# A change to a kernel

A Trainium2 kernel in raw Bass. Each change is traced through the code before it is run; then its result is given, and at the end why.

## The inputs

From the reference program:

~~~python
kernel_name = 'mk_adj_resnorm_d4_adj_r2_8dc669'
~~~

The reference program's inputs, by name, type and shape:

~~~text
x: float32 [32, 256, 256]
adj: float32 [32, 256, 256]
nodemask: bool [32, 256]
L0_gnn_W: float32 [256, 512]
L1_gnn_W1: float32 [256, 256]
L1_gnn_b1: float32 [256]
L1_gnn_W2: float32 [256, 256]
L1_gnn_b2: float32 [256]
L1_gnn_W3: float32 [256, 256]
L1_gnn_b3: float32 [256]
L2_gnn_W_qkv: float32 [256, 1536]
L2_gnn_W_out: float32 [512, 256]
L2_gnn_b_out: float32 [256]
L3_gnn_W_qk: float32 [128, 256]
L3_gnn_W_v: float32 [256, 256]
~~~

## The kernel

This version passes the check below. Parts that the changes do not touch are left out, as marked.

~~~python
from contextlib import ExitStack
import numpy as np
import concourse.bass as bass
from concourse import mybir
F32 = mybir.dt.float32
F32R = mybir.dt.float32r
ALU = mybir.AluOpType
ACT = mybir.ActivationFunctionType
AX = mybir.AxisListType
def graph_blocks_kernel(nc, x_d, adj_d, nodemask, xT_d, adjT_d, w0_d, w123_d, L1_b1, L1_b2, L1_b3, wqkv_d, wout_d,
                        L2_bout, w3_d, out):
    G, N, F = out.shape
    P = 128
    NT = N // P
    FT = F // P
    D = 64
    HEADS = wout_d.shape[0] * wout_d.shape[1] // D
    PAIRS = HEADS // 2
    INNER = HEADS * D
    LN_EPS, DEG_EPS = 1e-5, 1e-6
    MIX = 0.33
    ADJS = 4
    QK_SCALE = D ** -0.5
    BIG = 2.0 ** 100
    L3C = 2 * D + F
    HALF = 16
# ... lines 27 to 29 left out
    with ctx:
        def sb(name, shape, dt=F32):
            return ctx.enter_context(nc.sbuf_tensor(name, shape, dt))
        def sem(name):
            return ctx.enter_context(nc.semaphore(name))
        def sems(name, n=2):
            return [sem(f"{name}_{i}") for i in range(n)]
# ... lines 37 to 47 left out
        w0 = [sb(f"w0_{s}", [P, FT, 2 * F], F32R) for s in "hl"]
# ... lines 49 to 109 left out
        early_sup, early_hidT = ([o[:, 2 * i:2 * i + 2] for o in oT] for i in range(2))
        def fT_of(g):
            return x3T if g == 1 else fT
        def sup_of(g):
            return early_sup if g == 1 else sup
        def hid_of(g):
            return x3_pre if g == 1 else hid
        def hidT_of(g):
            return early_hidT if g == 1 else hidT
        bn = sb("bn", [P, 4, NT, 6])
        mv = sb("mv", [P, 4, NT, 2])
        rstd = sb("rstd", [P, 4, NT])
        psum = ctx.enter_context(nc.psum_tensor("psum", [P, 8, 512], F32))
        SUP0 = 0
        SELF = 2
        AGG = 3
        X1T = 2
        GCN = 5
        X2T = 3
        VALUES = 6
        Y = 4
        X3T = 4
        PROJ3 = 0
        ADJK = 4
        GATE_ROW = 5
        GATE_COL = 5
        SUP = (5, 4, 1)
        HID = (1, 5)
        QK = (3, 6, 1, 0)
        SCORES = (2, 6, 4, 0)
        PROBT = ((6, 1), (7, 6), (2, 3), (5, 0))
        PV = (6, 7, 1, 0)
        MASK = 0
        def bank(n):
            return psum[:, n]
        def bank2(n):
            return psum[:, n:n + 2]
        def halves(ap):
            return ap.rearrange("p (a b) -> p a b", a=2)
        dma_w0, dma_w123 = sems("dma_w0"), sems("dma_w123", 3)
        (dma_mask, dma_w3, dma_wqkv, dma_wout, dma_biases) = (
            sem(n) for n in ("dma_mask", "dma_w3", "dma_wqkv", "dma_wout", "dma_biases"))
        dma_x, dma_adj, dma_mask_row, dma_out = (sems(n) for n in ("dma_x", "dma_adj", "dma_mask_row", "dma_out"))
        dma_xT, dma_adjT = sems("dma_xT"), sems("dma_adjT")
        pool_const, pool_ident = sem("pool_const"), sem("pool_ident")
        pool_var, pool_rstd = sems("pool_var", 4), sems("pool_rstd", 4)
        (pe_mask, pe_w0, pe_w3, pe_xT, pe_adjT, pe_sup0, pe_self, pe_agg, pe_x1T, pe_gcn, pe_x2T, pe_v,
         pe_qk, pe_scores, pe_probT, pe_pv, pe_y, pe_x3T, pe_proj3, pe_adjk, pe_gate_row, pe_gate_col) = (
            sem(n) for n in ("pe_mask", "pe_w0", "pe_w3", "pe_xT", "pe_adjT", "pe_sup0", "pe_self", "pe_agg",
                             "pe_x1T", "pe_gcn", "pe_x2T", "pe_v", "pe_qk", "pe_scores", "pe_probT", "pe_pv",
                             "pe_y", "pe_x3T", "pe_proj3", "pe_adjk", "pe_gate_row", "pe_gate_col"))
        pe_sup, pe_hid = sems("pe_sup", 3), sems("pe_hid")
        (act_w, act_mask, act_mask_fp, act_xT, act_adjT, act_deg, act_exp_adj, act_minus_big, act_sup0, act_self,
         act_x1T, act_x2T, act_v, act_qk, act_exp, act_probT, act_oT, act_x3T, act_qkv3, act_gate_exp,
         act_gate_col) = (
# ... lines 165 to 180 left out
        def once(g):
            return min(g + 1, G)
        def nth(g, p):
            return min(PAIRS * g + p + 1, PAIRS * G)
        def nth2(g, p, i):
            return min(2 * (PAIRS * g + p) + i + 1, 2 * PAIRS * G)
        def live(g):
            return 0 <= g < G
        def loaded(g):
            return 16 * (g // 2 + 1)
        def reuse(eng, semaphore, n):
            if n > 0:
                eng.wait_ge(semaphore, n)
        W0, W1, W2, W3TH, W_QKV, W_OUT, W_LAST = 1, 3, 4, 5, 6, 8, 9
        BIAS_DMAS = 4
        FIRST, LAST = 5, G + 1
# ... lines 197 to 199 left out
            def fetch(dst, src, g, semaphore):
                sp.dma_start(dst[:, g % 2], src[bass.ds(g, 1)].rearrange("g p n f -> (g p) n f")) \
                    .then_inc(semaphore[g % 2], 16)
            def load_x(g):
                fetch(xT_sb, xT_d, g, dma_xT)
            def load_adjT(g):
                fetch(adjT_sb, adjT_d, g, dma_adjT)
            def load_adj(g):
                fetch(adj_sb, adj_d, g, dma_adj)
            def load_nodes(g):
                fetch(x_sb, x_d, g, dma_x)
                sp.dma_start(mask_row[:, g % 2], nodemask[bass.ds(g, 1)].broadcast_to([P, N])) \
                    .then_inc(dma_mask_row[g % 2], 16)
            def load_rest(g):
                load_adjT(g)
                load_adj(g)
                load_nodes(g)
# ... lines 217 to 226 left out
            def store(g):
                b = g % 2
                sp.wait_ge(dve_y, once(g))
                sp.dma_start(out_d[bass.ds(g, 1)].rearrange("g p n f -> (g p) n f"), y_sb[:, b]) \
                    .then_inc(dma_out[b], 16)
            sp.dma_start(mask_all_u8[:, :], nodemask).then_inc(dma_mask, 16)
            load_x(0)
            def load_w0(half):
                sp.dma_start(w0_raw[:, :, (1 - half) * F:(2 - half) * F], w0_d[half]).then_inc(dma_w0[half], 16)
            def load_w123(i):
                sp.dma_start(w123_raw[:, i], w123_d[i]).then_inc(dma_w123[i], 16)
# ... lines 238 to 286 left out
            def slot(s):
                norm_rstd(3, s - 4)
                norm_rstd(1, s)
                norm_rstd(2, s - 2)
                norm_rstd(0, s + 1)
            def first_graphs():
                norm_rstd(0, 0)
                norm_rstd(0, 1)
                norm_rstd(1, 0)
                norm_rstd(0, 2)
                norm_rstd(1, 1)
                norm_rstd(1, 2)
                norm_rstd(2, 0)
                norm_rstd(0, 3)
                norm_rstd(2, 1)
                norm_rstd(1, 3)
                norm_rstd(0, 4)
                norm_rstd(3, 0)
                norm_rstd(1, 4)
                norm_rstd(2, 2)
                norm_rstd(0, 5)
            def last_graphs():
                norm_rstd(3, G - 3)
                norm_rstd(2, G - 1)
                norm_rstd(3, G - 2)
                norm_rstd(3, G - 1)
# ... lines 313 to 317 left out
        def _(act):
            def copy(dst, src, scale=1.0):
                return nc.scalar.activation(dst, src, ACT.Copy, scale=scale)
            def weight_hi(dst, src):
                return copy(dst, src).then_inc(act_w, 1)
            def w0_hi(half):
                act.wait_ge(dma_w0[half], 16)
                cols = slice((1 - half) * F, (2 - half) * F)
                weight_hi(w0[0][:, :, cols], w0_raw[:, :, cols])
            def w123_hi(i):
                act.wait_ge(dma_w123[i], 16)
                weight_hi(w123[0][:, i], w123_raw[:, i])
            def wqkv_hi(k):
                act.wait_ge(dma_wqkv, 16)
                weight_hi(wqkv[0][:, k].rearrange("p i (h d) -> p i h d", d=D),
                          wqkv_raw[:, k].rearrange("p (h i d) -> p i h d", i=3, d=D))
            def wout_hi():
                act.wait_ge(dma_wout, 16)
                weight_hi(wout[0][:, :, :], wout_raw[:, :, :])
            def w3_hi():
                act.wait_ge(dma_w3, 16)
                weight_hi(w3[0][:, :, :], w3_raw[:, :, :])
            def masks():
                act.wait_ge(dma_mask, 16)
                copy(mask_all[:, :], mask_all_u8[:, :]).then_inc(act_mask_fp, 1)
                act.wait_ge(pe_mask, 1)
                copy(mask_col[:, :, :], bank(MASK)[:, 0:NT * G].rearrange("p (t g) -> p t g", t=NT))
                copy(big_col[:, :, :], bank(MASK)[:, 0:NT * G].rearrange("p (t g) -> p t g", t=NT), scale=BIG) \
                    .then_inc(act_mask, 1)
            def x_hi(g):
                if not live(g):
                    return
                act.wait_ge(dma_xT[g % 2], loaded(g))
                copy(fT_of(g)[0][:, :, :], xT_sb[:, g % 2]).then_inc(act_xT, 1)
            def adj_hi(g):
                if not live(g):
                    return
                act.wait_ge(dma_adjT[g % 2], loaded(g))
                copy(adjT[0][:, g % ADJS], adjT_sb[:, g % 2]).then_inc(act_adjT, 1)
            def degrees(g):
                if not live(g):
                    return
                act.wait_ge(dma_adj[g % 2], loaded(g))
                reuse(act, dve_rdeg, once(g - 1))
                for t in range(NT):
                    last = nc.scalar.activation(adj_junk[:, t], adj_sb[:, g % 2, t], ACT.Copy,
                                                accum_out=deg[:, t:t + 1])
                last.then_inc(act_deg, 1)
            def adj_exp(g):
                if not live(g):
                    return
                act.wait_ge(dma_adj[g % 2], loaded(g))
                reuse(act, dve_extra, once(g - 1))
                nc.scalar.activation(exp_adj[:, :, :], adj_sb[:, g % 2], ACT.Exp, scale=-1.0) \
                    .then_inc(act_exp_adj, 1)
            def mask_bias(g):
                if not live(g):
                    return
                act.wait_ge(dma_mask_row[g % 2], loaded(g))
                if g == 0:
                    act.wait_ge(act_mask, 1)
                for t in range(NT):
                    last = nc.scalar.activation(minus_big[:, g % 2, t], mask_row[:, g % 2], ACT.Copy,
                                                bias=-BIG, scale=big_col[:, t, g:g + 1])
                last.then_inc(act_minus_big, 1)
            def sup0_hi(g):
                if not live(g):
                    return
                if g == 1:
                    act.wait_ge(pe_sup0, once(g))
                elif g == 2:
                    act.wait_ge(pe_sup0, once(g))
                else:
                    reuse(act, pe_gcn, once(g - 1))
                    act.wait_ge(pe_sup0, once(g))
                copy(sup_of(g)[0][:, :, :], halves(bank(SUP0))).then_inc(act_sup0, 1)
            def self_copy(g):
                if not live(g):
                    return
                act.wait_ge(pe_self, once(g))
                reuse(act, dve_agg, once(g - 1))
                copy(self_part[:, :, :], halves(bank(SELF))).then_inc(act_self, 1)
            def x1_hi(g):
                if not live(g):
                    return
                act.wait_ge(pe_x1T, once(g))
                copy(fT_of(g)[0][:, :, :], halves(bank(X1T))).then_inc(act_x1T, 1)
            def sup_hi(layer, g):
                if not live(g):
                    return
                act.wait_ge(pe_sup[layer], once(g))
                copy(sup_of(g)[0][:, :, :], halves(bank(SUP[layer]))).then_inc(act_sup[layer], 1)
            def hidden(layer, g):
                if not live(g):
                    return
                if g == 0 and layer == 0:
                    act.wait_ge(dma_biases, 16 * BIAS_DMAS)
                act.wait_ge(pe_hid[layer], once(g))
                for h in range(FT):
                    last = nc.scalar.activation(hid_of(g)[:, h], bank(HID[layer])[:, h * N:(h + 1) * N], ACT.Relu,
                                                bias=(b1_col, b2_col)[layer][:, h:h + 1])
                last.then_inc(act_hid[layer], 1)
            def hidden_hi(layer, g):
                if not live(g):
                    return
                act.wait_ge(act_hid[layer], once(g))
                copy(hidT_of(g)[0][:, :, :], hid_of(g)[:, :, :]).then_inc(act_hid_hi[layer], 1)
            def x2_hi(g):
                if not live(g):
                    return
                act.wait_ge(pe_x2T, once(g))
                copy(x2T[0][:, :, :], halves(bank(X2T))).then_inc(act_x2T, 1)
            def values(g):
                if not live(g):
                    return
                act.wait_ge(pe_v, once(g))
                copy(v_sb[:, :, :], bank2(VALUES), scale=MIX).then_inc(act_v, 1)
            def qk_hi(g, p):
                if not live(g):
                    return
                act.wait_ge(pe_qk, nth(g, p))
                if p == 2:
                    act.wait_ge(pe_scores, nth(g, p - 2))
                copy(qkT[0][:, p % 2], halves(bank(QK[p]))).then_inc(act_qk, 1)
            def exps(g, p, i):
                if not live(g):
                    return
                act.wait_ge(dve_scores, nth2(g, p, i))
                for h in range(2):
                    last = nc.scalar.activation(prob[:, p % 2, i, h], prob[:, p % 2, i, h], ACT.Exp,
                                                bias=shift[:, p % 2, h, i:i + 1], scale=-1.0,
                                                accum_out=psum_exp[:, p % 2, h, i:i + 1])
                last.then_inc(act_exp, 1)
            def probs_t(g, p, h):
                if not live(g):
                    return
                act.wait_ge(pe_probT, nth2(g, p, h))
                copy(probT[:, p % 2, h], halves(bank(PROBT[p][h]))).then_inc(act_probT, 1)
            def out_hi(g, p):
                if not live(g):
                    return
                act.wait_ge(pe_pv, nth(g, p))
                copy(oT[0][:, p], bank(PV[p])[:, 0:N]).then_inc(act_oT, 1)
            def x3_hi(g):
                if not live(g):
                    return
                act.wait_ge(pe_x3T, once(g))
                copy(x3T[0][:, :, :], halves(bank(X3T))).then_inc(act_x3T, 1)
            def tail_qkv(g):
                if not live(g):
                    return
                act.wait_ge(pe_proj3, once(g))
                copy(qkv3[:, :, :], bank2(PROJ3)[:, :, 0:L3C]).then_inc(act_qkv3, 1)
            def gate_exps(g):
                if not live(g):
                    return
                act.wait_ge(dve_gate_shift, once(g))
                nc.scalar.activation(gate_exp[:, :], bank(GATE_ROW)[0:1, 0:N], ACT.Exp, bias=gate_shift[:, :],
                                     scale=-1.0, accum_out=gate_sum[:, :]).then_inc(act_gate_exp, 1)
            def gate_column(g):
                if not live(g):
                    return
                act.wait_ge(pe_gate_col, once(g))
                copy(gate_col[:, :], bank(GATE_COL)[:, 0:NT]).then_inc(act_gate_col, 1)
            def slot(s):
                probs_t(s - 3, 2, 0)
# ... lines 484 to 500 left out
                adj_exp(s)
                exps(s - 2, 1, 1)
                mask_bias(s - 1)
                adj_hi(s)
                sup_hi(2, s - 1)
                sup0_hi(s)
                values(s - 2)
                self_copy(s)
                qk_hi(s - 2, 3)
                gate_column(s - 4)
                probs_t(s - 2, 0, 0)
                probs_t(s - 2, 0, 1)
                probs_t(s - 2, 1, 0)
                probs_t(s - 2, 1, 1)
# ... lines 515 to 527 left out
            def first_graphs():
                x_hi(0)
                w0_hi(0)
                w0_hi(1)
                adj_hi(0)
                sup0_hi(0)
                x_hi(1)
                degrees(0)
                self_copy(0)
                mask_bias(0)
                adj_exp(0)
                adj_hi(1)
                w123_hi(0)
                w123_hi(1)
                sup0_hi(1)
# ... lines 543 to 562 left out
                mask_bias(1)
                sup_hi(0, 1)
                x2_hi(0)
                hidden(0, 1)
                hidden_hi(0, 1)
                sup0_hi(2)
                adj_exp(2)
                qk_hi(0, 0)
                qk_hi(0, 1)
                self_copy(2)
                sup_hi(1, 1)
                exps(0, 0, 0)
                exps(0, 0, 1)
                exps(0, 1, 0)
                exps(0, 1, 1)
                qk_hi(0, 2)
# ... lines 579 to 614 left out
                adj_exp(3)
                exps(1, 1, 0)
                hidden_hi(1, 2)
                degrees(3)
                degrees(4)
                exps(1, 1, 1)
                self_copy(3)
                sup_hi(2, 2)
                sup0_hi(3)
                values(1)
                qk_hi(1, 3)
                probs_t(1, 0, 0)
                probs_t(1, 0, 1)
                probs_t(1, 1, 0)
                probs_t(1, 1, 1)
                exps(1, 2, 0)
# ... lines 631 to 655 left out
                exps(2, 0, 1)
                exps(2, 1, 0)
                exps(2, 1, 1)
                qk_hi(2, 2)
                hidden(1, 3)
                hidden_hi(1, 3)
                self_copy(4)
                adj_exp(4)
                sup_hi(2, 3)
                mask_bias(3)
                sup0_hi(4)
                values(2)
                qk_hi(2, 3)
                gate_column(0)
                probs_t(2, 0, 0)
                probs_t(2, 0, 1)
                x2_hi(3)
                probs_t(2, 1, 0)
# ... lines 674 to 732 left out
        def _(dve):
            V_ = nc.vector
            def f32(ap):
                return ap.bitcast(F32)
            def lo(dst, src, hi_part):
                return V_.tensor_tensor(dst, src, f32(hi_part), ALU.subtract)
            def weight_lo(dst, src, hi_part, number, last=True):
                dve.wait_ge(act_w, number)
                step = lo(dst, src, hi_part)
                if last:
                    step.then_inc(dve_w, 1)
            def wqkv_lo(k):
                for i in range(3):
                    weight_lo(wqkv[1][:, k, i].rearrange("p (h d) -> p h d", d=D),
                              wqkv_raw[:, k].rearrange("p (h i d) -> p i h d", i=3, d=D)[:, i],
                              wqkv[0][:, k, i].rearrange("p (h d) -> p h d", d=D), W_QKV + k, last=i == 2)
            def w0_lo(half):
                cols = slice((1 - half) * F, (2 - half) * F)
                weight_lo(w0[1][:, :, cols], w0_raw[:, :, cols], w0[0][:, :, cols], W0 + half)
            def w123_lo(i):
                weight_lo(w123[1][:, i], w123_raw[:, i], w123[0][:, i], W1 + i)
            def wout_lo():
                weight_lo(wout[1][:, :, :], wout_raw[:, :, :], wout[0][:, :, :], W_OUT)
            def w3_lo():
                weight_lo(w3[1][:, :, :], w3_raw[:, :, :], w3[0][:, :, :], W_LAST)
            def norm_sums(k, src):
                for t in range(NT):
                    last = V_.bn_stats(out=bn[:, k, t], in_=src[:, t])
                last.then_inc(dve_bn[k], 1)
# ... lines 762 to 773 left out
            def norm_mean(k, g):
                if not live(g):
                    return
                dve.wait_ge(dve_bn[k], once(g))
                for t in range(NT):
                    last = V_.bn_aggr(out=mv[:, k, t], in_=bn[:, k, t])
                last.then_inc(dve_mv[k], 1)
            def norm_apply(k, g):
# ... lines 782 to 789 left out
                for t in range(NT):
                    last = V_.tensor_scalar(dst[:, t], src[:, t], mv[:, k, t, 0:1], rstd[:, k, t:t + 1],
                                            ALU.subtract, ALU.mult)
                last.then_inc(dve_y if k == 3 else dve_x[k], 1)
            def x_lo(g):
                if not live(g):
                    return
                dve.wait_ge(act_xT, once(g))
                lo(fT_of(g)[1][:, :, :], xT_sb[:, g % 2], fT_of(g)[0][:, :, :]).then_inc(dve_xT, 1)
            def adj_lo(g):
                if not live(g):
                    return
                dve.wait_ge(act_adjT, once(g))
                lo(adjT[1][:, g % ADJS], adjT_sb[:, g % 2], adjT[0][:, g % ADJS]).then_inc(dve_adjT, 1)
            def degrees(g):
                if not live(g):
                    return
                dve.wait_ge(act_deg, once(g))
                V_.tensor_scalar(rdeg[:, :], deg[:, :], DEG_EPS, None, ALU.max).then_inc(dve_deg, 1)
                dve.wait_ge(dve_deg, once(g))
                V_.reciprocal(rdeg[:, :], rdeg[:, :]).then_inc(dve_rdeg, 1)
            def adj_sum(g):
                if not live(g):
                    return
                dve.wait_ge(act_exp_adj, once(g))
                V_.tensor_tensor(exp_adj[:, :, :], exp_adj[:, :, :], adj_sb[:, g % 2], ALU.add) \
                    .then_inc(dve_adj_sum, 1)
# ... lines 817 to 827 left out
                                                   op0=ALU.mult, op1=ALU.mult)
                last.then_inc(dve_extra, 1)
            def sup0_lo(g):
                if not live(g):
                    return
                dve.wait_ge(act_sup0, once(g))
                lo(sup_of(g)[1][:, :, :], halves(bank(SUP0)), sup_of(g)[0][:, :, :]).then_inc(dve_sup0, 1)
            def aggregate(g):
                if not live(g):
                    return
                dve.wait_ge(pe_agg, once(g))
                dve.wait_ge(act_self, once(g))
                dve.wait_ge(dve_rdeg, once(g))
                for t in range(NT):
                    last = V_.scalar_tensor_tensor(out=x1_pre[:, t], in0=bank(AGG)[:, t * F:(t + 1) * F],
                                                   scalar=rdeg[:, t:t + 1], in1=self_part[:, t],
                                                   op0=ALU.mult, op1=ALU.add)
                last.then_inc(dve_agg, 1)
            def relu_residual(g):
                if not live(g):
                    return
                dve.wait_ge(dma_x[g % 2], loaded(g))
                dve.wait_ge(dve_agg, once(g))
                V_.scalar_tensor_tensor(out=x1_pre[:, :, :], in0=x1_pre[:, :, :], scalar=0.0, in1=x_sb[:, g % 2],
                                        op0=ALU.max, op1=ALU.add).then_inc(dve_x1_pre, 1)
            def bias_sum(dst, src, row):
                return V_.tensor_tensor(dst, src, row[:, :].unsqueeze(1).broadcast_to([P, NT, F]), ALU.add)
            def x1_bias(g):
                if not live(g):
                    return
                if g == 0:
                    dve.wait_ge(dma_biases, 16 * BIAS_DMAS)
                bias_sum(x1_b3[:, :, :], x1[:, :, :], b3_row).then_inc(dve_x1_b3, 1)
            def x2_bias(g):
                if not live(g):
                    return
                bias_sum(x2_bout[:, g % 2], x2[:, :, :], bout_row).then_inc(dve_x2_bout, 1)
            def x1_lo(g):
                if not live(g):
                    return
                dve.wait_ge(act_x1T, once(g))
                lo(fT_of(g)[1][:, :, :], halves(bank(X1T)), fT_of(g)[0][:, :, :]).then_inc(dve_x1T, 1)
            def sup_lo(layer, g):
                if not live(g):
                    return
                dve.wait_ge(act_sup[layer], once(g))
                lo(sup_of(g)[1][:, :, :], halves(bank(SUP[layer])), sup_of(g)[0][:, :, :]).then_inc(dve_sup[layer], 1)
            def hidden_lo(layer, g):
                if not live(g):
                    return
                dve.wait_ge(act_hid_hi[layer], once(g))
                lo(hidT_of(g)[1][:, :, :], hid_of(g)[:, :, :], hidT_of(g)[0][:, :, :]).then_inc(dve_hid[layer], 1)
            def gcn_out(g):
                if not live(g):
                    return
                dve.wait_ge(pe_gcn, once(g))
                V_.tensor_tensor(x2_pre[:, :, :], halves(bank(GCN)), x1_b3[:, :, :], ALU.add) \
                    .then_inc(dve_x2_pre, 1)
            def x2_lo(g):
                if not live(g):
                    return
                dve.wait_ge(act_x2T, once(g))
                lo(x2T[1][:, :, :], halves(bank(X2T)), x2T[0][:, :, :]).then_inc(dve_x2T, 1)
            def qk_lo(g, p):
                if not live(g):
                    return
                dve.wait_ge(act_qk, nth(g, p))
                lo(qkT[1][:, p % 2], halves(bank(QK[p])), qkT[0][:, p % 2]).then_inc(dve_qk, 1)
# ... lines 896 to 906 left out
            def recip_sums(g, p):
                if not live(g):
                    return
                dve.wait_ge(act_exp, nth2(g, p, 1))
                dve.wait_ge(act_exp, nth2(g, p, 0))
                V_.reciprocal(rsum[:, p % 2], psum_exp[:, p % 2]).then_inc(dve_rsum, 1)
# ... lines 913 to 922 left out
            def out_lo(g, p):
                if not live(g):
                    return
                dve.wait_ge(act_oT, nth(g, p))
                lo(oT[1][:, p], bank(PV[p])[:, 0:N], oT[0][:, p]).then_inc(dve_oT, 1)
            def attention_out(g):
                if not live(g):
                    return
                dve.wait_ge(pe_y, once(g))
                dve.wait_ge(dve_x2_bout, once(g))
                V_.tensor_tensor(x3_pre[:, :, :], halves(bank(Y)), x2_bout[:, g % 2], ALU.add) \
                    .then_inc(dve_x3_pre, 1)
            def x3_lo(g):
                if not live(g):
                    return
                dve.wait_ge(act_x3T, once(g))
                lo(x3T[1][:, :, :], halves(bank(X3T)), x3T[0][:, :, :]).then_inc(dve_x3T, 1)
# ... lines 940 to 956 left out
            def gate_maximum(g):
                if not live(g):
                    return
                dve.wait_ge(pe_gate_row, once(g))
                V_.tensor_reduce(gate_shift[:, :], bank(GATE_ROW)[0:1, 0:N], AX.X, ALU.min).then_inc(dve_gate_shift, 1)
# ... lines 962 to 1328 left out
        def _(pe):
            mm = nc.tensor.matmul
            HI, LO = 0, 1
            ALL = ((0, 0), (0, 1), (1, 0))
            LEFT_LATE = (((0, 0), (0, 1)), ((1, 0),))
            RIGHT_LATE = (((0, 0), (1, 0)), ((0, 1),))
            def product(dst, terms, passes=ALL, opens=True, closes=True):
                steps = [(left[a], right[b]) for left, right in terms for a, b in passes]
                for n, (left, right) in enumerate(steps):
                    last = mm(dst, left, right, start=opens and n == 0, stop=closes and n == len(steps) - 1)
                return last
            def cut(parts, *index):
                return [a[index] for a in parts]
            A = slice(None)
            def block_of(i, size=P):
                return slice(i * size, (i + 1) * size)
            def transpose_tiles(dst, src):
                for r in range(2):
                    for t in range(2):
                        last = nc.tensor.transpose(dst[:, r * N + t * P:r * N + (t + 1) * P],
                                                   src[:, t, block_of(r)], ident[:, :])
                return last
            def keep_busy(free_bank, count):
                for _ in range(count):
                    nc.tensor.transpose(bank(free_bank)[:, 0:P], ident[:, :], ident[:, :])
            def nodes_product(dst, left, right, part, late=LEFT_LATE):
                for t in range(NT):
                    last = product(dst[:, t * F:(t + 1) * F],
                                   [(cut(left, A, k, block_of(t)), cut(right, A, k)) for k in range(FT)],
                                   late[part], opens=part == HI and t == 0, closes=part == LO and t == NT - 1)
                return last
            def weights(g, number):
                if g == 0:
                    pe.wait_ge(dve_w, number)
            def mask_columns():
                pe.wait_ge(act_mask_fp, 1)
                for t in range(NT):
                    last = nc.tensor.transpose(bank(MASK)[:, t * G:(t + 1) * G], mask_all[:, block_of(t)],
                                               ident[0:G, 0:G])
                last.then_inc(pe_mask, 1)
            def support0(g, part):
                if not live(g):
                    return
                if part == HI:
                    weights(g, W0)
                    reuse(pe, act_oT, nth(g - 3, 3))
                    pe.wait_ge(act_xT, once(g))
                    reuse(pe, dve_oT, nth(g - 3, 3))
                else:
                    pe.wait_ge(dve_xT, once(g))
                last = nodes_product(bank(SUP0), fT_of(g), [w[:, :, F:2 * F] for w in w0], part)
                if part == LO:
                    last.then_inc(pe_sup0, 1)
            def self_product(g):
                if not live(g):
                    return
                weights(g, W0 + 1)
                if g == 2:
                    reuse(pe, act_x1T, once(g - 1))
                    reuse(pe, dve_x1T, once(g - 1))
                    pe.wait_ge(dve_xT, once(g))
                else:
                    pe.wait_ge(dve_xT, once(g))
                    reuse(pe, act_self, once(g - 1))
                for part in (HI, LO):
                    last = nodes_product(bank(SELF), fT_of(g), [w[:, :, 0:F] for w in w0], part)
                last.then_inc(pe_self, 1)
            def aggregate(g, part):
                if not live(g):
                    return
                if part == HI:
                    pe.wait_ge(act_sup0, once(g))
                    pe.wait_ge(dve_adjT, once(g))
                    pe.wait_ge(act_adjT, once(g))
                    reuse(pe, dve_scores, nth2(g - 2, 0, 1))
                else:
                    pe.wait_ge(dve_sup0, once(g))
                last = nodes_product(bank(AGG), [a[:, g % ADJS] for a in adjT], sup_of(g), part, RIGHT_LATE)
                if part == LO:
                    last.then_inc(pe_agg, 1)
            def x1_transpose(g):
                if not live(g):
                    return
                if g == 0:
                    pe.wait_ge(act_self, once(g + 1))
                    pe.wait_ge(dve_x[0], once(g))
                else:
                    pe.wait_ge(dve_x[0], once(g))
                transpose_tiles(bank(X1T), x1).then_inc(pe_x1T, 1)
            def support(layer, g, part):
                if not live(g):
                    return
                if part == HI:
                    weights(g, W1 + layer)
                    if layer == 2:
                        reuse(pe, dve_qk, nth(g - 1, layer))
                    if layer == 0:
                        pe.wait_ge(act_x1T, once(g))
                        reuse(pe, dve_x2_pre, once(g - 1))
                    if layer == 1:
                        pe.wait_ge(act_hid_hi[0], once(g))
                    if layer == 2:
                        pe.wait_ge(act_hid_hi[1], once(g))
                else:
                    if layer == 0:
                        pe.wait_ge(dve_x1T, once(g))
                    if layer == 1:
                        pe.wait_ge(dve_hid[0], once(g))
                    if layer == 2:
                        pe.wait_ge(dve_hid[1], once(g))
                last = nodes_product(bank(SUP[layer]), hidT_of(g) if layer else fT_of(g), [w[:, layer] for w in w123], part)
                if part == LO:
                    last.then_inc(pe_sup[layer], 1)
            def hidden(layer, g, part):
                if not live(g):
                    return
                if part == HI:
                    pe.wait_ge(act_sup[layer], once(g))
                    pe.wait_ge(dve_adjT, once(g))
                    if layer == 0:
                        reuse(pe, act_qkv3, once(g - 3))
                else:
                    pe.wait_ge(dve_sup[layer], once(g))
                last = nodes_product(bank(HID[layer]), sup_of(g), [a[:, g % ADJS] for a in adjT], part)
                if part == LO:
                    last.then_inc(pe_hid[layer], 1)
            def gcn_out(g, part):
                if not live(g):
                    return
                if part == HI:
                    pe.wait_ge(act_sup[2], once(g))
                else:
                    pe.wait_ge(dve_sup[2], once(g))
                last = nodes_product(bank(GCN), [a[:, g % ADJS] for a in adjT], sup_of(g), part, RIGHT_LATE)
                if part == LO:
                    last.then_inc(pe_gcn, 1)
            def x2_transpose(g):
                if not live(g):
                    return
                pe.wait_ge(dve_x[1], once(g))
                transpose_tiles(bank(X2T), x2).then_inc(pe_x2T, 1)
            def values(g, part):
                if not live(g):
                    return
                if part == HI:
                    weights(g, W_QKV + 1)
                    if g == 31:
                        pe.wait_ge(act_probT, nth2(g, 1, 1))
                        pe.wait_ge(act_x2T, once(g))
                    else:
                        pe.wait_ge(act_x2T, once(g))
                        pe.wait_ge(dve_scores, nth2(g, 1, 1))
                else:
                    pe.wait_ge(dve_x2T, once(g))
                for t in range(NT):
                    last = product(bank(VALUES + t), [(cut(x2T, A, k, block_of(t)), cut(wqkv, A, k, 2)) for k in range(FT)],
                                   LEFT_LATE[part], opens=part == HI, closes=part == LO)
                if part == LO:
                    last.then_inc(pe_v, 1)
            def qk(g, p):
                if not live(g):
                    return
                weights(g, W_QKV + 1)
                if (p, g) == (2, 31):
                    reuse(pe, act_qkv3, once(g - 2))
                    pe.wait_ge(dve_x2T, once(g))
                else:
                    pe.wait_ge(dve_x2T, once(g))
                    if p == 1:
                        reuse(pe, dve_oT, nth(g - 1, p - 1))
                    if p == 2:
                        reuse(pe, act_oT, nth(g - 1, p))
                        reuse(pe, dve_oT, nth(g - 1, p))
                    if p == 0:
                        pe.wait_ge(act_x2T, once(g))
                for i in range(2):
                    last = product(bank(QK[p])[:, i * N:(i + 1) * N],
                                   [(cut(wqkv, A, k, i, block_of(p)), cut(x2T, A, k)) for k in range(FT)])
                last.then_inc(pe_qk, 1)
            def scores(g, p):
                if not live(g):
                    return
                if (p, g) == (0, 0):
                    pe.wait_ge(act_self, once(g + 2))
                    pe.wait_ge(dve_qk, nth(g, 0))
                else:
# ... lines 1515 to 1519 left out
                    if p == 3:
                        pe.wait_ge(act_probT, nth2(g, p - 3, 1))
                    if p == 2:
                        reuse(pe, act_gate_col, once(g - 2))
# ... lines 1524 to 1532 left out
            def probs_t(g, p, h):
                if not live(g):
                    return
                if (p, h, g) == (0, 0, 31):
                    pe.wait_ge(dve_prob, nth2(g, 0, 0))
                else:
                    pe.wait_ge(dve_prob, nth2(g, p, h))
                    if p == 1 and h == 1:
                        pe.wait_ge(act_probT, nth2(g, p - 1, 0))
                    if p == 2 and h == 1:
                        pe.wait_ge(act_qk, nth(g + 1, p - 2))
                        pe.wait_ge(dve_qk, nth(g + 1, p - 2))
                    if p == 0 and h == 0:
                        pe.wait_ge(act_v, once(g))
                    if p == 3 and h == 1:
                        reuse(pe, act_qkv3, once(g - 1))
                transpose_tiles(bank(PROBT[p][h]), prob[:, p % 2, :, h]).then_inc(pe_probT, 1)
            def attend(g, p):
                if not live(g):
                    return
                if (p, g) == (2, 30):
                    pe.wait_ge(act_qk, nth(g + 1, 2))
                    pe.wait_ge(act_probT, nth2(g, 2, 1))
                    pe.wait_ge(act_probT, nth2(g, 2, 0))
                    pe.wait_ge(dve_qk, nth(g + 1, 2))
                    pe.wait_ge(act_v, once(g))
# ... lines 1559 to 1571 left out
            def project_out(g, part):
                if not live(g):
                    return
                if part == HI:
                    weights(g, W_OUT)
                    pe.wait_ge(dve_oT, nth(g, 2))
                    pe.wait_ge(dve_oT, nth(g, 1))
                    pe.wait_ge(dve_oT, nth(g, 0))
                else:
                    pe.wait_ge(dve_oT, nth(g, 3))
                for t in range(NT):
                    last = product(bank(Y)[:, t * F:(t + 1) * F],
                                   [(cut(oT, A, p, block_of(t)), cut(wout, A, p)) for p in ((0, 1, 2), (3,))[part]],
                                   opens=part == HI and t == 0, closes=part == LO and t == NT - 1)
                if part == LO:
                    last.then_inc(pe_y, 1)
            def x3_transpose(g):
                if not live(g):
                    return
                pe.wait_ge(dve_scores, nth2(g + 1, 2, 1))
                pe.wait_ge(dve_x[2], once(g))
                transpose_tiles(bank(X3T), x3).then_inc(pe_x3T, 1)
            def tail_project(g, part):
                if not live(g):
                    return
                if part == HI:
                    weights(g, W_LAST)
                    pe.wait_ge(act_x3T, once(g))
                    pe.wait_ge(dve_scores, nth2(g + 1, 3, 1))
                else:
                    pe.wait_ge(dve_x3T, once(g))
                for t in range(NT):
                    last = product(bank(PROJ3 + t)[:, 0:L3C],
                                   [(cut(x3T, A, k, block_of(t)), cut(w3, A, k)) for k in range(FT)],
                                   LEFT_LATE[part], opens=part == HI, closes=part == LO)
                if part == LO:
                    last.then_inc(pe_proj3, 1)
# ... lines 1609 to 1629 left out
            def gate_column(g):
                if not live(g):
                    return
                pe.wait_ge(dve_gate_prob, once(g))
                pe.wait_ge(act_gate_exp, once(g))
                pe.wait_ge(dve_x2_pre, once(g + 3))
                for t in range(NT):
                    last = nc.tensor.transpose(bank(GATE_COL)[:, t:t + 1], gate_prob[:, block_of(t)], one[:, :])
                last.then_inc(pe_gate_col, 1)
            def slot(s):
# ... lines 1640 to 1648 left out
                attend(s - 4, 2)
                attend(s - 4, 3)
                gate_row(s - 5)
                support(1, s - 2, HI)
                support(1, s - 2, LO)
                qk(s - 3, 2)
                support0(s - 1, HI)
                hidden(1, s - 2, HI)
                hidden(1, s - 2, LO)
                support0(s - 1, LO)
                self_product(s - 1)
                project_out(s - 4, HI)
                project_out(s - 4, LO)
                support(2, s - 2, HI)
                support(2, s - 2, LO)
                values(s - 3, HI)
                gcn_out(s - 2, HI)
# ... lines 1666 to 1683 left out
                tail_project(s - 4, HI)
                support(0, s - 1, HI)
                support(0, s - 1, LO)
                tail_project(s - 4, LO)
                qk(s - 2, 1)
            def first_graphs():
                support0(0, HI)
                support0(0, LO)
                self_product(0)
                aggregate(0, HI)
                aggregate(0, LO)
                support0(1, HI)
                support0(1, LO)
                self_product(1)
                keep_busy(7, 4)
                aggregate(1, HI)
                x1_transpose(0)
                keep_busy(7, 3)
                support(0, 0, HI)
                support(0, 0, LO)
# ... lines 1704 to 1707 left out
                support(1, 0, HI)
                support(1, 0, LO)
                keep_busy(7, 4)
                hidden(1, 0, HI)
                hidden(1, 0, LO)
                x1_transpose(1)
                support0(2, HI)
                support(2, 0, HI)
                support(2, 0, LO)
                keep_busy(7, 3)
                gcn_out(0, HI)
                gcn_out(0, LO)
                support0(2, LO)
                self_product(2)
                support(0, 1, HI)
                support(0, 1, LO)
                x2_transpose(0)
                hidden(0, 1, HI)
                hidden(0, 1, LO)
                qk(0, 0)
# ... lines 1728 to 1768 left out
                support(1, 2, HI)
                support(1, 2, LO)
                qk(1, 2)
                hidden(1, 2, HI)
                hidden(1, 2, LO)
                project_out(0, HI)
                support0(3, HI)
                project_out(0, LO)
                self_product(3)
                support(2, 2, HI)
                support(2, 2, LO)
                values(1, HI)
                gcn_out(2, HI)
                support0(3, LO)
                gcn_out(2, LO)
                values(1, LO)
                aggregate(3, HI)
                aggregate(3, LO)
                qk(1, 3)
                probs_t(1, 0, 0)
# ... lines 1789 to 1904 left out
_INS = ["x", "adj", "nodemask", "xT", "adjT", "w0", "w123", "L1_gnn_b1", "L1_gnn_b2", "L1_gnn_b3", "wqkv", "wout",
        "L2_gnn_b_out", "w3"]
def kernel(**inputs):
# ... lines 1908 to 1911 left out
    def by_partition(a):
        return a.reshape(a.shape[:-2] + (-1, 128, a.shape[-1])).swapaxes(-3, -2)
# ... lines 1914 to 1917 left out
    w0 = inputs["L0_gnn_W"]
# ... lines 1919 to 1925 left out
    for name in _INS:
        a = _np.ascontiguousarray(inputs[name])
        arrays[f"in_{name}"] = a
        args.append(nc.dram_tensor(f"in_{name}", a.shape, _mybir.dt.from_np(a.dtype), kind="ExternalInput").ap())
    args.append(nc.dram_tensor("out_0", out_shape, F32, kind="ExternalOutput").ap())
# ... lines 1931 to 1934 left out
~~~

## The check

Each version is built for the chip and then run in the instruction-level simulator with its race detector on. The run must end, and the outputs must be finite and agree with the reference within bounds. A version can fail by a data race, a semaphore race, a deadlock, NaN or inf, wrong values, a read of memory that it has not written, or a refusal by the build. The simulator fills memory that was never written with NaN and refuses most reads of bytes that still belong to an earlier tile. The race detector takes semaphore waits and drains, with what follows from them, as order. Queue order serves between TensorE's matmuls and transposes, except in the row-tile case below; on another engine it does not order a compute instruction's write after an earlier compute instruction's read, whatever the distance. It also counts as data races, when nothing orders them, two engines on one PSUM bank and 32-partition quadrant, reads included; two matmuls from different row tiles of one tiling mode into one bank and quadrant; and two Pool instructions in which different Q7 cores both read or both write the same 16 partitions, the cores being counted from each operand's start partition. A wait on an engine's compute instruction covers its earlier compute instructions. Most reads of SBUF or PSUM bytes last written under another tensor's name are refused, padding included.

## Change 1, to the kernel above

~~~diff
--- before.py
+++ after.py
@@ -120,8 +120,8 @@
         mv = sb("mv", [P, 4, NT, 2])
         rstd = sb("rstd", [P, 4, NT])
         psum = ctx.enter_context(nc.psum_tensor("psum", [P, 8, 512], F32))
-        SUP0 = 0
-        SELF = 2
+        FRONT = (0, 2)
+        OWN, SUPPORT = 0, 1
         AGG = 3
         X1T = 2
         GCN = 5
@@ -144,6 +144,8 @@
             return psum[:, n]
         def bank2(n):
             return psum[:, n:n + 2]
+        def front(part):
+            return psum[:, FRONT[0]:FRONT[1] + 1:FRONT[1] - FRONT[0], part * F:(part + 1) * F]
         def halves(ap):
             return ap.rearrange("p (a b) -> p a b", a=2)
         dma_w0, dma_w123 = sems("dma_w0"), sems("dma_w123", 3)
@@ -153,9 +155,9 @@
         dma_xT, dma_adjT = sems("dma_xT"), sems("dma_adjT")
         pool_const, pool_ident = sem("pool_const"), sem("pool_ident")
         pool_var, pool_rstd = sems("pool_var", 4), sems("pool_rstd", 4)
-        (pe_mask, pe_w0, pe_w3, pe_xT, pe_adjT, pe_sup0, pe_self, pe_agg, pe_x1T, pe_gcn, pe_x2T, pe_v,
+        (pe_mask, pe_w0, pe_w3, pe_xT, pe_adjT, pe_front, pe_agg, pe_x1T, pe_gcn, pe_x2T, pe_v,
          pe_qk, pe_scores, pe_probT, pe_pv, pe_y, pe_x3T, pe_proj3, pe_adjk, pe_gate_row, pe_gate_col) = (
-            sem(n) for n in ("pe_mask", "pe_w0", "pe_w3", "pe_xT", "pe_adjT", "pe_sup0", "pe_self", "pe_agg",
+            sem(n) for n in ("pe_mask", "pe_w0", "pe_w3", "pe_xT", "pe_adjT", "pe_front", "pe_agg",
                              "pe_x1T", "pe_gcn", "pe_x2T", "pe_v", "pe_qk", "pe_scores", "pe_probT", "pe_pv",
                              "pe_y", "pe_x3T", "pe_proj3", "pe_adjk", "pe_gate_row", "pe_gate_col"))
         pe_sup, pe_hid = sems("pe_sup", 3), sems("pe_hid")
@@ -384,19 +386,19 @@
                 if not live(g):
                     return
                 if g == 1:
-                    act.wait_ge(pe_sup0, once(g))
+                    act.wait_ge(pe_front, once(g))
                 elif g == 2:
-                    act.wait_ge(pe_sup0, once(g))
+                    act.wait_ge(pe_front, once(g))
                 else:
                     reuse(act, pe_gcn, once(g - 1))
-                    act.wait_ge(pe_sup0, once(g))
-                copy(sup_of(g)[0][:, :, :], halves(bank(SUP0))).then_inc(act_sup0, 1)
+                    act.wait_ge(pe_front, once(g))
+                copy(sup_of(g)[0][:, :, :], front(SUPPORT)).then_inc(act_sup0, 1)
             def self_copy(g):
                 if not live(g):
                     return
-                act.wait_ge(pe_self, once(g))
+                act.wait_ge(pe_front, once(g))
                 reuse(act, dve_agg, once(g - 1))
-                copy(self_part[:, :, :], halves(bank(SELF))).then_inc(act_self, 1)
+                copy(self_part[:, :, :], front(OWN)).then_inc(act_self, 1)
             def x1_hi(g):
                 if not live(g):
                     return
@@ -504,8 +506,8 @@
                 adj_hi(s)
                 sup_hi(2, s - 1)
                 sup0_hi(s)
+                self_copy(s)
                 values(s - 2)
-                self_copy(s)
                 qk_hi(s - 2, 3)
                 gate_column(s - 4)
                 probs_t(s - 2, 0, 0)
@@ -531,9 +533,9 @@
                 w0_hi(1)
                 adj_hi(0)
                 sup0_hi(0)
+                self_copy(0)
                 x_hi(1)
                 degrees(0)
-                self_copy(0)
                 mask_bias(0)
                 adj_exp(0)
                 adj_hi(1)
@@ -566,10 +568,10 @@
                 hidden(0, 1)
                 hidden_hi(0, 1)
                 sup0_hi(2)
+                self_copy(2)
                 adj_exp(2)
                 qk_hi(0, 0)
                 qk_hi(0, 1)
-                self_copy(2)
                 sup_hi(1, 1)
                 exps(0, 0, 0)
                 exps(0, 0, 1)
@@ -618,9 +620,9 @@
                 degrees(3)
                 degrees(4)
                 exps(1, 1, 1)
-                self_copy(3)
                 sup_hi(2, 2)
                 sup0_hi(3)
+                self_copy(3)
                 values(1)
                 qk_hi(1, 3)
                 probs_t(1, 0, 0)
@@ -659,11 +661,11 @@
                 qk_hi(2, 2)
                 hidden(1, 3)
                 hidden_hi(1, 3)
-                self_copy(4)
                 adj_exp(4)
                 sup_hi(2, 3)
                 mask_bias(3)
                 sup0_hi(4)
+                self_copy(4)
                 values(2)
                 qk_hi(2, 3)
                 gate_column(0)
@@ -831,7 +833,8 @@
                 if not live(g):
                     return
                 dve.wait_ge(act_sup0, once(g))
-                lo(sup_of(g)[1][:, :, :], halves(bank(SUP0)), sup_of(g)[0][:, :, :]).then_inc(dve_sup0, 1)
+                dve.wait_ge(act_self, once(g))
+                lo(sup_of(g)[1][:, :, :], front(SUPPORT), sup_of(g)[0][:, :, :]).then_inc(dve_sup0, 1)
             def aggregate(g):
                 if not live(g):
                     return
@@ -1366,33 +1369,28 @@
                     last = nc.tensor.transpose(bank(MASK)[:, t * G:(t + 1) * G], mask_all[:, block_of(t)],
                                                ident[0:G, 0:G])
                 last.then_inc(pe_mask, 1)
-            def support0(g, part):
+            def front_product(g, part):
                 if not live(g):
                     return
                 if part == HI:
-                    weights(g, W0)
+                    weights(g, W0 + 1)
                     reuse(pe, act_oT, nth(g - 3, 3))
                     pe.wait_ge(act_xT, once(g))
                     reuse(pe, dve_oT, nth(g - 3, 3))
+                    reuse(pe, act_self, once(g - 1))
+                    if g == 2:
+                        reuse(pe, act_x1T, once(g - 1))
+                        reuse(pe, dve_x1T, once(g - 1))
+                    else:
+                        reuse(pe, dve_scores, nth2(g - 2, 0, 1))
                 else:
                     pe.wait_ge(dve_xT, once(g))
-                last = nodes_product(bank(SUP0), fT_of(g), [w[:, :, F:2 * F] for w in w0], part)
+                x = fT_of(g)
+                for t in range(NT):
+                    last = product(bank(FRONT[t]), [(cut(x, A, k, block_of(t)), cut(w0, A, k)) for k in range(FT)],
+                                   LEFT_LATE[part], opens=part == HI, closes=part == LO)
                 if part == LO:
-                    last.then_inc(pe_sup0, 1)
-            def self_product(g):
-                if not live(g):
-                    return
-                weights(g, W0 + 1)
-                if g == 2:
-                    reuse(pe, act_x1T, once(g - 1))
-                    reuse(pe, dve_x1T, once(g - 1))
-                    pe.wait_ge(dve_xT, once(g))
-                else:
-                    pe.wait_ge(dve_xT, once(g))
-                    reuse(pe, act_self, once(g - 1))
-                for part in (HI, LO):
-                    last = nodes_product(bank(SELF), fT_of(g), [w[:, :, 0:F] for w in w0], part)
-                last.then_inc(pe_self, 1)
+                    last.then_inc(pe_front, 1)
             def aggregate(g, part):
                 if not live(g):
                     return
@@ -1501,6 +1499,8 @@
                         reuse(pe, dve_oT, nth(g - 1, p))
                     if p == 0:
                         pe.wait_ge(act_x2T, once(g))
+                    if p == 3:
+                        pe.wait_ge(act_self, once(g + 2))
                 for i in range(2):
                     last = product(bank(QK[p])[:, i * N:(i + 1) * N],
                                    [(cut(wqkv, A, k, i, block_of(p)), cut(x2T, A, k)) for k in range(FT)])
@@ -1652,11 +1652,10 @@
                 support(1, s - 2, HI)
                 support(1, s - 2, LO)
                 qk(s - 3, 2)
-                support0(s - 1, HI)
+                front_product(s - 1, HI)
                 hidden(1, s - 2, HI)
                 hidden(1, s - 2, LO)
-                support0(s - 1, LO)
-                self_product(s - 1)
+                front_product(s - 1, LO)
                 project_out(s - 4, HI)
                 project_out(s - 4, LO)
                 support(2, s - 2, HI)
@@ -1687,14 +1686,12 @@
                 tail_project(s - 4, LO)
                 qk(s - 2, 1)
             def first_graphs():
-                support0(0, HI)
-                support0(0, LO)
-                self_product(0)
+                front_product(0, HI)
+                front_product(0, LO)
                 aggregate(0, HI)
                 aggregate(0, LO)
-                support0(1, HI)
-                support0(1, LO)
-                self_product(1)
+                front_product(1, HI)
+                front_product(1, LO)
                 keep_busy(7, 4)
                 aggregate(1, HI)
                 x1_transpose(0)
@@ -1711,14 +1708,13 @@
                 hidden(1, 0, HI)
                 hidden(1, 0, LO)
                 x1_transpose(1)
-                support0(2, HI)
                 support(2, 0, HI)
                 support(2, 0, LO)
                 keep_busy(7, 3)
                 gcn_out(0, HI)
                 gcn_out(0, LO)
-                support0(2, LO)
-                self_product(2)
+                front_product(2, HI)
+                front_product(2, LO)
                 support(0, 1, HI)
                 support(0, 1, LO)
                 x2_transpose(0)
@@ -1772,14 +1768,13 @@
                 hidden(1, 2, HI)
                 hidden(1, 2, LO)
                 project_out(0, HI)
-                support0(3, HI)
                 project_out(0, LO)
-                self_product(3)
                 support(2, 2, HI)
                 support(2, 2, LO)
                 values(1, HI)
                 gcn_out(2, HI)
-                support0(3, LO)
+                front_product(3, HI)
+                front_product(3, LO)
                 gcn_out(2, LO)
                 values(1, LO)
                 aggregate(3, HI)
~~~

### Trace

**Step 1. Hunks in order.**
- Constants: `SUP0`, `SELF` become `FRONT = (0, 2)`, with `OWN, SUPPORT = 0, 1`.
- `front(part)`: a view of banks 0 and 2, columns `part*F:(part+1)*F`.
- Semaphores: `pe_sup0` and `pe_self` merge into `pe_front`.
- ACT `sup0_hi` and `self_copy` wait on `pe_front` and read both banks.
- ACT order (slot, first graphs 0, 2, 3, 4): `self_copy` goes directly behind `sup0_hi`.
- DVE `sup0_lo`: adds a wait on `act_self`, reads `front(SUPPORT)`.
- PE `front_product` replaces `support0` and `self_product`.
- PE `qk`, p == 3: adds a wait `act_self >= once(g + 2)`.
- PE order in slot and first graphs: merged calls; HI of graphs 2 and 3 moves later.

**Step 2. Shapes.** `halves` on one bank with N = F = 256 gives [128, 2, 256]. `front(1)` slices `psum[:, 0:3:2, 256:512]`, also [128, 2, 256], with partitions from dim 0. The matmul writes `bank(FRONT[t])`, 512 fp32, from `cut(w0, A, k)`, which is [128, 512]. That is exactly one 2 KiB bank, the limit in the Trainium skill's PSUM page. `w0_lo(0)` fills columns F:2F and `w0_lo(1)` fills 0:F, so OWN = columns 0:F and SUPPORT = F:2F match the old slices. Values are placed correctly.

**Step 3. Accumulation.** For t = 0, HI starts bank 0 with `start` on n == 0; t = 1 starts bank 2. LO has `opens=False` and adds left-low times right-high. In the slot only `hidden(1, s - 2)` on bank 5 lies between HI and LO. No zero region of bank 0 or 2 is cleared between them.

**Step 4. Weights.** `weights(g, W0 + 1)` waits `dve_w >= 2`, so both halves of both w0 parts are written before graph 0's product. It is no longer enough to have half 0, and the line asks for both.

**Step 5. Before front(g): are banks 0 and 2 free?**
g = 0: `act_xT >= 1`; the place of `masks()` is left out, and the bank 0 use there is unchanged.
g = 1: PE has issued `aggregate(0, LO)`, which waited `dve_sup0 >= 1`, and front waits `act_self >= 1`. All three readers of graph 0 are done.
g = 2: bank 2 last held X1T of graph 1; waits `act_x1T >= 2`, `dve_x1T >= 2` close that.
g = 3: bank 2 held scores(1,0); `nth2(1, 0, 1)` = 10 on `dve_scores`. `act_oT >= 4` also covers the earlier ACT copy of PROBT[2][0] of graph 0. A middle g = 10 uses `nth2(8, 0, 1)` = 66. The last live g follows the same form.

**Step 6. Does the new scores wait deadlock?** For g = 3, `values(1, HI)` stands before `front_product(3, HI)` and waits `dve_scores >= nth2(1, 1, 1)` = 12, more than 10. In the slot, `values(s - 3, HI)` needs scores(s-3, 1), and no scores call stands between `attend(s - 4, 2)` and it. Therefore scores(s-3, 0) was issued earlier than front. No cycle is visible.

**Step 7. ACT order.** `self_copy(2)` waits `pe_front >= 3` and `dve_agg >= 2`. `sup0_hi(2)` before it already waits the same PE increment. Once `self_copy(g)` is done, `sup0_hi(g)` is covered too, so `act_self` speaks for both ACT reads. `sup` overwriting: for g = 2 front(2, LO) follows `gcn_out(0, LO)`; for g = 3 the `pe_gcn >= 3` wait remains.

**Step 8. ACT against DVE.** Both `self_copy` and `sup0_lo` read banks 0 and 2. The new `dve.wait_ge(act_self, once(g))` separates them. The PSUM page counts read against read on a bank and quadrant as a collision, so this line is necessary and present.

**Step 9. After front(g), bank 0.** The next visible writer is `qk(g - 2, 3)`. It now waits `act_self >= once(g)`. For DVE, `aggregate(3, LO)` precedes `qk(1, 3)` and waits `dve_sup0 >= 4`. That closes graph 3.

**Step 10. After front(g), bank 2, ordinary graph.** `x1_transpose(g)` waits `dve_x[0]`, which depends on `pe_agg(g)`, whose LO pass waited `dve_sup0(g)`. The DVE read of bank 2 is closed this way for the graph's own transpose.

**Step 11. Bank 2 for graphs 0 and 1.** The first-graph order is `front_product(1, LO)`, `keep_busy(7, 4)`, `aggregate(1, HI)`, `x1_transpose(0)`. The transpose of graph 0 writes all 512 columns of bank 2, which holds graph 1's front result for node tile 1.
Readers of that result: `sup0_hi(1)`, `self_copy(1)`, and now DVE `sup0_lo(1)` through `front(SUPPORT)`. Previously `sup0_lo(1)` read only bank 0.
Waits of the transpose: `act_self >= once(1)` = 2 and `dve_x[0] >= 1`. The first covers ACT only. The second is graph 0's normalisation, which depends on graph 0's aggregate and not on `dve_sup0 >= 2`.
`aggregate(1, HI)` waits `act_sup0`; the `dve_sup0 >= 2` wait is in its LO pass, which is not issued before the transpose. No printed wait protects the DVE read.

**Step 12. Can DVE queue order close it?** Only if `sup0_lo(1)` precedes `norm_apply(0, 0)` on DVE. That order is left out. The printed PE list fills time with `keep_busy(7, 3)` after the transpose while the LO pass is still not issued, which points to graph 1's low part arriving late. In that case `self_copy(1)` releases both `sup0_lo(1)` and PE `x1_transpose(0)`, and they meet on bank 2 in all quadrants.

**Step 13. scores(0, 0).** It writes bank 2 after front(2), waiting `act_self >= 3` and `dve_qk >= 1`. `aggregate(2, HI)` waits `dve_scores >= 2`, so it comes later and cannot protect `sup0_lo(2)`. Here ACT runs `sup0_hi(2)` before `qk_hi(0, 0)`, so a matching DVE order would close it; that order is left out.

**Step 14. Weighing.** Arithmetic, shapes, accumulation and ACT handoffs hold. The weak place is the support half moved into bank 2, with DVE as a new reader and `x1_transpose(0)` still asking only for `act_self` of graph 1's readers. A data race there is the likeliest first failure, with `scores(0, 0)` second. A pass would rest on the unseen DVE order.

Verdict before the run: it fails with a data race (chance of passing: 38 in 100).

### Result

The version passed the check. It also gave the right result on a Trainium2 chip.

## Why change 1 passed

A near version failed with a data race:

~~~text
PsumBankConflict: PSUM bank conflict (core 0): DVE READ(psum) and the earlier Activation READ(psum) both use PSUM bank 0, partitions 0-31, and nothing orders them: the earlier instruction is Activation instruction #12 and engine DVE is only synchronized with Activation instructions through #8.
Prior Instruction I-1047 : ACT Activation wait:S[pe_front]>=1 out=[dt.float32@self_part_set:[[512, 128], [1, 512]]] in=[dt.float32@psum_set:[[4096, 128], [1024, 2], [1, 256]], 0, 1, 0] func=ActivationFunctionType.Copy  update:S[act_self]++1
[cut]
~~~

From that version to this one (the hunks that bear on the fault; 9 others are left out):

~~~diff
--- before.py
+++ after.py
@@ -534,7 +534,7 @@
                 adj_hi(0)
                 sup0_hi(0)
+                self_copy(0)
                 x_hi(1)
                 degrees(0)
-                self_copy(0)
                 mask_bias(0)
                 adj_exp(0)
@@ -834,4 +834,5 @@
                     return
                 dve.wait_ge(act_sup0, once(g))
+                dve.wait_ge(act_self, once(g))
                 lo(sup_of(g)[1][:, :, :], front(SUPPORT), sup_of(g)[0][:, :, :]).then_inc(dve_sup0, 1)
             def aggregate(g):
~~~

The two support halves now lie in banks 0 and 2, the same banks that `self_copy` reads on ACT. `sup0_lo` on DVE reads them too, at other columns. The deciding rule comes from the message and the Trainium skill's PSUM page: two engines on one bank and quadrant collide, reads included. `dve.wait_ge(act_self, once(g))` keeps them apart.

The near version had only `dve.wait_ge(act_sup0, once(g))`. Its message names Activation #12, with `wait:S[pe_front]>=1` and `S[act_self]++1`, so `self_copy(0)`. Counting back over `degrees(0)` (two instructions) and `x_hi(1)` gives #8 as `sup0_hi(0)`, exactly what `act_sup0` covers. The DVE reader is likely `sup0_lo(0)`; the message does not name it.

Placing `self_copy` behind `sup0_hi` makes the added wait cheap. The order matters elsewhere as well (not run). With `self_copy(3)` ahead of `sup_hi(2, 2)`, ACT would wait for `front_product(3, LO)`, which stands behind `gcn_out(2, HI)` and its wait on `act_sup[2]`. At g == 2 the `dve_scores` wait would need `scores(0, 0)`, which itself waits `act_self >= 3`; the `else` removes that cycle.

For `x1_transpose(0)` against `sup0_lo(1)` the passing run shows an order. It comes likely from the DVE queue order, which is left out.

The trace in hindsight. Step 8 found the real hazard and its closing line. Steps 11, 12 and 14 then turned an unclosed question into the forecast. Step 11 says "No printed wait protects the DVE read"; the transpose waits `dve_x[0]`, which would cover `sup0_lo(1)` only if that stood earlier on DVE. The order of `sup0_lo(1)` and `norm_apply(0, 0)` was open. Step 12 guessed it from `keep_busy(7, 3)`, a filler that says nothing about DVE order. The printed evidence left that order open, so the forecast of a data race rested on a guess. The passing run reports neither the race of step 11 nor that of step 13.

Step 6 tested the scores wait from g = 3 only. The risky trip was g = 2, where `scores(0, 0)` has `pe.wait_ge(act_self, once(g + 2))`; the `else` closes it. Step 9 closed the DVE read for graph 3 alone and left later graphs untested. The numbers 10, 12 and 66 are right.

To carry over. When a product is re-split so that two engines' operands share PSUM banks, check every pair of readers as well as writers, and make the second reader wait on the first reader's own semaphore. Then check that the added or merged waits form no cycle at the first trips, where prologue order differs.
